# A change to a kernel

A Trainium2 kernel in raw Bass. Each change is traced through the code before it is run; then its result is given, and at the end why.

## The inputs

From the reference program:

~~~python
kernel_name = 'mk_decoder_postln_d1_seqx_r4_689a29'
~~~

The reference program's inputs, by name, type and shape:

~~~text
x: float32 [8, 256, 512]
fside_S2_0: float32 [256]
ctx_2048: float32 [8, 256, 512]
L0_attn_q1_w: float32 [512, 512]
L0_attn_k1_w: float32 [512, 512]
L0_attn_q2_w: float32 [512, 512]
L0_attn_k2_w: float32 [512, 512]
L0_attn_v_w: float32 [512, 512]
L0_attn_o_w: float32 [512, 512]
L0_attn_lambda_param: float32 [16]
L0_xattn_k: float32 [32, 512]
L0_ffn_w1: float32 [1365, 512]
L0_ffn_w3: float32 [1365, 512]
L0_ffn_w2: float32 [512, 1365]
~~~

## The kernel

This version passes the check below. Parts that the changes do not touch are left out, as marked.

~~~python
from contextlib import ExitStack
import numpy as np
import concourse.bass as bass
from concourse import mybir
F32 = mybir.dt.float32
F16 = mybir.dt.float16
I32 = mybir.dt.int32
ALU = mybir.AluOpType
ACT = mybir.ActivationFunctionType
AX = mybir.AxisListType.X
RMAX = bass.bass_isa.ReduceOp.max
RADD = bass.bass_isa.ReduceOp.add
ds = bass.ds
P = 128
B, S, D = 8, 256, 512
H, HD = 16, 32
KC = D // P
SB = S // P
PER_BLK = P // HD
NBLK = H // PER_BLK
FILTERS, CH = 32, 8
HID = 1365
HC = -(-HID // P)
WCOLS = KC * HC * P
EPS = 1e-5
EXP_MASK = 0x7F800000
RSQRT_SEED = 1597463007.0
Y2_SCALE = 1024.0
G_SCALE = 2.0 ** -24
CX, CQ1, CK1, CQ2, CK2, CV, CO, CK, CLAM = range(9)
NMAX = 9
def wait(eng, sem, value):
    if not (isinstance(value, int) and value <= 0):
        eng.wait_ge(sem, value)
def wait_alone(eng, sem, value, passed):
    if not (isinstance(value, int) and value <= 0):
        eng.wait_ge(sem, value)
        if not isinstance(value, int):
            eng.sem_inc(passed, 1)
class Chain:
    def __init__(self, eng, sem, base=0, passed=None):
        self.eng, self.sem, self.base, self.passed, self.n = eng, sem, base, passed, 0
    def then(self, ins):
        self.n += 1
        ins.then_inc(self.sem, 1)
        wait_alone(self.eng, self.sem, self.base + self.n, self.passed)
RSQRT_STEPS = 1 + 1 + 3 * 4
def rsqrt(chain, eng, out, var, tmp, which=slice(None)):
    safe, square = (x[:, which] for x in tmp)
    chain.then(eng.tensor_scalar(safe, var, EPS, None, ALU.add))
    chain.then(eng.tensor_scalar(out.bitcast(I32), safe.bitcast(I32), -0.5, RSQRT_SEED, ALU.mult, ALU.add))
    for _ in range(3):
        chain.then(eng.tensor_tensor(square, out, out, ALU.mult))
# ... lines 54 to 59 stand in the diff
def x_part(k):
    return slice(k * X_PART, (k + 1) * X_PART)
def weight_hi(act, t, staged, i):
    act.activation(t["w"](0, i), staged, ACT.Copy, scale=t["scale"][:, CQ1 + i:CQ1 + i + 1]).then_inc(t["w_hi_ready"], 1)
def weight_lo(dve, t, staged, i):
    dve.wait_ge(t["w_hi_ready"], i + 1)
    dve.scalar_tensor_tensor(out=t["w"](1, i), in0=staged, scalar=t["scale"][:, CQ1 + i:CQ1 + i + 1],
                             in1=t["w"](0, i), op0=ALU.mult, op1=ALU.subtract).then_inc(t["w_lo_ready"], 1)
def prepare(nc, t, d):
    with ExitStack() as ctx:
        sb = lambda name, shape, dt: ctx.enter_context(nc.sbuf_tensor(name, shape, dt))
        sem = lambda name: ctx.enter_context(nc.semaphore(name))
        w_stage = sb("w_stage", [P, EARLY, KC * D], F32)
        staged = lambda i: w_stage[:, i, :] if i < EARLY else t["late_stage"](i)
        x_stage = sb("x_stage", [P, B * KC * S], F32)
        filt = sb("filt", [FILTERS, D + P], F32)
        filt_halves = sb("filt_halves", [FILTERS, 2, D + P], F16)
        lam = sb("lam", [P, H], F32)
        part_max = sb("part_max", [P, NMAX], F32)
        x_max = sb("x_max", [P, X_PIECES], F32)
        maxima = sb("maxima", [P, NMAX], F32)
        pow2 = sb("pow2", [P, NMAX], F32)
        tmp = sb("prep_tmp", [P, 4], F32)
        w_loaded = [sem(f"w_loaded{i}") for i in range(6)]
        x_loaded = [sem(f"x_all_loaded{k}") for k in range(X_PIECES)]
        x_piece = lambda k: slice(k * (B * KC * S // X_PIECES), (k + 1) * (B * KC * S // X_PIECES))
        filt_loaded, lam_loaded = sem("filt_loaded"), sem("lam_loaded")
        max_ready, all_max, scaled = sem("max_ready"), sem("all_max"), sem("scales_ready")
        prep_chain = sem("prep_chain")
        filt_hi_ready, filt_lo_ready, filt_stored = sem("filt_hi_ready"), sem("filt_lo_ready"), sem("filt_stored")
        ident_zero, ident_ready = sem("ident_zero"), sem("ident_ready")
        block = ctx.enter_context(nc.Block())
        @block.sync
        def _(sp):
            sp.dma_start(filt[:], d["filt"]).then_inc(filt_loaded, 16)
            sp.dma_start(lam[:], d["lam"].rearrange("(o h) -> o h", o=1).broadcast_to([P, H])).then_inc(lam_loaded, 16)
            for k in range(X_PIECES):
# ... lines 97 to 104 left out
        def _(pool):
# ... lines 106 to 113 left out
        def _(act):
# ... lines 115 to 121 left out
        def _(dve):
            ch = Chain(dve, prep_chain)
# ... lines 124 to 128 left out
            ch.then(dve.tensor_scalar(part_max[:, CLAM:CLAM + 1], part_max[:, CLAM:CLAM + 1], 1.0, None, ALU.add))
# ... lines 130 to 139 left out
            ch.then(dve.tensor_scalar(pow2[:].bitcast(I32), maxima[:].bitcast(I32), EXP_MASK, None, ALU.bitwise_and))
# ... lines 141 to 147 left out
            ch.then(dve.tensor_tensor(tmp[:, 0:1], un[:, CX:CX + 1], un[:, CX:CX + 1], ALU.mult))
            ch.then(dve.tensor_tensor(tmp[:, 2:3], un[:, CQ1:CQ1 + 1], un[:, CK1:CK1 + 1], ALU.mult))
            ch.then(dve.tensor_tensor(tmp[:, 3:4], un[:, CQ2:CQ2 + 1], un[:, CK2:CK2 + 1], ALU.mult))
            ch.then(dve.tensor_scalar(t["score_scale"][:], tmp[:, 2:4], tmp[:, 0:1], float(HD) ** -0.5, ALU.mult, ALU.mult))
            ch.then(dve.tensor_tensor(tmp[:, 1:2], un[:, CX:CX + 1], un[:, CLAM:CLAM + 1], ALU.mult))
            ch.then(dve.tensor_tensor(tmp[:, 2:3], un[:, CV:CV + 1], un[:, CO:CO + 1], ALU.mult))
            ch.then(dve.tensor_tensor(t["attn_unscale"][:], tmp[:, 1:2], tmp[:, 2:3], ALU.mult))
# ... lines 155 to 175 left out
PIECES = 3 * HC
# ... lines 177 to 189 left out
def attention(nc, t, d):
    with ExitStack() as ctx:
        sb = lambda name, shape, dt: ctx.enter_context(nc.sbuf_tensor(name, shape, dt))
        sem = lambda name: ctx.enter_context(nc.semaphore(name))
# ... lines 194 to 203 left out
        ratio = sb("ratio", [P, 4, SB], F32)
# ... lines 205 to 214 left out
        moments = sb("moments", [P, SB, 2], F32)
        rstd = sb("rstd", [P, SB], F32)
        nt = [sb(f"newton{k}", [P, SB], F32) for k in range(2)]
# ... lines 218 to 234 left out
        rstd_chain, y1_ready, yT_done, yT_ready = sem("rstd_chain"), sem("y1_ready"), sem("yT_done"), sem("yT_ready")
# ... lines 236 to 251 left out
        def steps(eng, step, drain):
# ... lines 253 to 263 left out
        def _(sp):
# ... lines 265 to 270 left out
            def load_ctx(c):
                wait(sp, cmax_done, c - 2)
# ... lines 273 to 335 left out
        def _(pe):
# ... lines 337 to 342 left out
            def step(b, par, now, before):
# ... lines 344 to 346 left out
                for slot in range(H):
                    if now["attend"]:
# ... lines 349 to 351 left out
                        wait(pe, exp_done, b * H + slot - 1)
# ... lines 353 to 357 left out
                    if now["project"] and slot % 2 == 0:
                        blk, w_at = slot // 4, slot % 4
                        wait(pe, qk_lo, n * PAIRS + slot // 2 if now["attend"] else slot // 2 - 3)
# ... lines 361 to 374 left out
                    if now["attend"] and slot == V_SECOND:
                        if now["close"]:
                            wait(pe, yT_ready, m * 2)
# ... lines 378 to 380 left out
                    if now["close"] and slot in O_SLOTS:
                        s = O_SLOTS.index(slot)
# ... lines 383 to 395 left out
                    if now["close"] and slot in YT_SLOTS:
                        k = YT_SLOTS.index(slot)
# ... lines 398 to 410 left out
                    if (at := lagging(b, par, slot, PV_LAG, now)) is not None and at[1] % PER_BLK == PER_BLK - 1:
# ... lines 412 to 415 left out
                        wait(pe, o_whole_ready, q * NBLK + blk)
# ... lines 417 to 427 left out
                    if (at := lagging(b, par, slot, TR_LAG, now)) is not None:
                        q, h, _ = at
                        pe.wait_ge(mix_done, q * H + h + 1)
                        wait(pe, mixedT_ready, q * H + h)
# ... lines 432 to 506 left out
        def _(act):
            def load_scale(name, at):
                reg = act.alloc_register(name)
                act.reg_load(reg, at.bitcast(I32))
# ... lines 511 to 513 left out
            def split_x(n, par, k):
                act.wait_ge(xT_loaded, n * 16)
                wait(act, v_done, (n - 1) * SB)
                act.activation(x_hi[:, par, x_part(k)], xT[:, par, x_part(k)], ACT.Copy, scale=x_scale).then_inc(x_hi_ready, 1)
            def step(b, par, now, before):
                n, m = b + 1, b - 1
                for slot in range(H):
                    if before == PREPARE and slot == 0:
                        act.wait_ge(t["w_lo_ready"], 6)
                    if now["attend"]:
                        act.wait_ge(bias_ready, b * H + slot + 1)
                        wait(act, mix_done, b * H + slot - 3)
# ... lines 526 to 531 left out
                    if (at := lagging(b, par, slot, TR_LAG, now)) is not None:
                        q, h, _ = at
                        act.wait_ge(tr_done, q * H + h + 1)
                        act.copy(mixedT[:, h % PER_BLK, :, :], ps_t[:]).then_inc(mixedT_ready, 1)
                    if now["project"] and slot % 2 == 0:
                        blk, w = slot // 4, slot // 2 % 2
                        act.wait_ge(qk_done, n * PAIRS + slot // 2 + 1)
                        if w == 0:
                            wait(act, stacked, (n * NBLK + blk - 1) * COPIES * 16)
                        act.copy(qk[:, blk % 2, 0:4:2, w, :], pair_sum(slot, now)[:]).then_inc(qk_hi, 1)
                    if (at := lagging(b, par, slot, PV_LAG, now)) is not None and at[1] % PER_BLK == PER_BLK - 1:
                        q, h, _ = at
# ... lines 544 to 546 left out
                    if (at := lagging(b, par, slot, O_HI_LAG, now)) is not None and at[1] % PER_BLK == PER_BLK - 1:
                        q, h, _ = at
# ... lines 549 to 551 left out
                    if now["project"] and slot == V_FIRST:
                        act.wait_ge(v_done, n * SB + 1)
                        wait(act, pv_done, (n - 1) * NBLK)
# ... lines 555 to 558 left out
                    if now["close"] and slot in YT_SLOTS:
                        k = YT_SLOTS.index(slot)
# ... lines 561 to 566 left out
                    if before is None and slot in LATE_HI_SLOTS:
                        i = EARLY + LATE_HI_SLOTS.index(slot)
                        weight_hi(act, t, t["late_stage"](i), i)
                    if now["project"] and slot in X_HI_SLOTS:
                        split_x(n + 1, par, X_HI_SLOTS.index(slot))
# ... lines 572 to 593 left out
        def _(pool):
            def step(b, par, now, before):
                m = b - 1
                for slot in range(H):
                    if (at := lagging(b, par, slot, SPREAD_LAG, now)) is not None and at[1] % PER_BLK == PER_BLK - 1:
                        q, h, _ = at
# ... lines 600 to 606 left out
                    if (at := lagging(b, par, slot, O_LO_LAG, now)) is not None and at[1] % PER_BLK == PER_BLK - 1:
                        q, h, _ = at
# ... lines 609 to 611 left out
                    if now["close"] and slot == STATS_SLOTS[-1]:
                        wait_alone(pool, moments_done, (m + 1) * SB, passed)
                        rsqrt(Chain(pool, rstd_chain, m * RSQRT_STEPS, passed), pool, rstd[:], moments[:, :, 1], nt)
# ... lines 615 to 624 left out
        def _(dve):
# ... lines 626 to 628 left out
            def ctx_scale():
                dve.wait_ge(ctx_all_done, 1)
                ch = Chain(dve, ctx_chain)
                pow2, unscale, scale = ctx_pow2[:, 0:1], ctx_pow2[:, 1:2], t["ctx_scal"][:, 0:1]
                ch.then(dve.tensor_scalar(unscale, ps_g[:, P:P + 1], 1e-30, None, ALU.max))
                ch.then(dve.tensor_scalar(pow2.bitcast(I32), unscale.bitcast(I32), EXP_MASK, None, ALU.bitwise_and))
# ... lines 635 to 639 left out
            def weight_limits():
                mean, limit, scal = t["w_mean"], t["limit"], t["ffn_scal"]
                dve.wait_ge(wall_done, 1)
                ch = Chain(dve, limit_chain)
                ch.then(dve.tensor_scalar(mean[:], ps_p[:, 0, 0:3], float(np.float32(1.0 / (HID * D))), None, ALU.mult))
# ... lines 645 to 650 left out
            def split_x(n, par, k):
                dve.wait_ge(x_hi_ready, n * 2 + k + 1)
                wait(dve, v_done, (n - 1) * SB)
                dve.scalar_tensor_tensor(out=x_lo[:, par, x_part(k)], in0=xT[:, par, x_part(k)], scalar=t["scale"][:, CX:CX + 1],
                                         in1=x_hi[:, par, x_part(k)], op0=ALU.mult, op1=ALU.subtract).then_inc(x_lo_ready, 1)
            def step(b, par, now, before):
                n, m = b + 1, b - 1
                for slot in range(H):
# ... lines 659 to 665 left out
                    if inverse is not None:
                        q, h, _ = inverse
# ... lines 668 to 673 left out
                    if inverse is not None:
                        q, h, _ = inverse
                        dve.wait_ge(inv_done, q * H + h + 1)
                        dve.scalar_tensor_tensor(out=ratio[:, h % 4], in0=sums[:, h % 4, 0], scalar=t["neg_lam"][:, h:h + 1],
# ... lines 678 to 682 left out
                    if (at := lagging(b, par, slot, MIX_LAG, now)) is not None:
                        q, h, _ = at
                        dve.wait_ge(ratio_ready, q * H + h + 1)
                        wait(dve, tr_done, q * H + h - 1)
                        for s in range(SB):
                            ins = dve.scalar_tensor_tensor(out=mixed[:, h % 2, s, :], in0=probs[:, h % 4, 1, s, :], scalar=ratio[:, h % 4, s:s + 1],
                                                           in1=probs[:, h % 4, 0, s, :], op0=ALU.mult, op1=ALU.add)
                        ins.then_inc(mix_done, 1)
                    if (at := lagging(b, par, slot, O_LAG, now)) is not None and at[1] % PER_BLK == PER_BLK - 1:
                        q, h, _ = at
                        blk = h // PER_BLK
                        dve.wait_ge(inv_rows_ready, q * NBLK + blk + 1)
                        wait(dve, o_lo_ready, q * NBLK + blk)
                        dve.scalar_tensor_tensor(out=o_whole[:], in0=ps_o[:, 0:S], scalar=t["scale"][:, CLAM:CLAM + 1], in1=inv_rows[:],
                                                 op0=ALU.mult, op1=ALU.mult).then_inc(o_whole_ready, 1)
                    if now["close"] and slot in STATS_SLOTS:
                        s = STATS_SLOTS.index(slot)
                        dve.wait_ge(resid_done, m * SB + s + 1)
                        dve.bn_stats(stats[:, s, :], resid[:, s, :]).then_inc(stats_done, 1)
                    if now["close"] and slot in RESID_SLOTS:
                        s = RESID_SLOTS.index(slot)
                        dve.wait_ge(proj_done, m * SB + s + 1)
                        if s == 0:
                            dve.wait_ge(rows_loaded, (m + 1) * 16)
                            if isinstance(b, int):
                                wait(dve, y1_ready, m * SB)
                        dve.scalar_tensor_tensor(out=resid[:, s, :], in0=ps_g[:], scalar=t["attn_unscale"][:, 0:1],
                                                 in1=x_rows[:, s, :], op0=ALU.mult, op1=ALU.add).then_inc(resid_done, 1)
                    if now["project"] and slot in SUM_SLOTS:
                        k = SUM_SLOTS.index(slot)
                        dve.wait_ge(chunk_loaded, (n + 1) * 16)
                        dve.tensor_reduce(t["w_sums"][:, ds(n, 1), k:k + 1], w_chunk[:, k:k + 1, :].unsqueeze(1), AX, ALU.add,
                                          apply_absolute_value=True).then_inc(chunk_summed, 1)
                    if now["close"] and slot in STATS_SLOTS:
                        s = STATS_SLOTS.index(slot)
                        wait_alone(dve, stats_done, m * SB + s + 1, passed)
                        dve.bn_aggr(moments[:, s, :], stats[:, s, :]).then_inc(moments_done, 1)
                    if now["close"] and slot in Y1_SLOTS:
                        s = Y1_SLOTS.index(slot)
                        dve.wait_ge(rstd_chain, (m + 1) * RSQRT_STEPS)
                        if isinstance(b, int):
                            wait(dve, yT_done, (m - 1) * 2)
                            wait(dve, y1_stored, (m - 1) * 16)
                        dve.tensor_scalar(y1[:, 1 - par, s, :], resid[:, s, :], moments[:, s, 0:1], rstd[:, s:s + 1],
                                          ALU.subtract, ALU.mult).then_inc(y1_ready, 1)
                    if before is None and slot in LATE_LO_SLOTS:
                        i = EARLY + LATE_LO_SLOTS.index(slot)
                        weight_lo(dve, t, t["late_stage"](i), i)
                    if now["project"] and slot in X_LO_SLOTS:
                        split_x(n + 1, par, X_LO_SLOTS.index(slot))
                    if now == FIRST and slot in CTX_MAX_SLOTS:
                        ctx_maximum(CTX_MAX_SLOTS.index(slot))
# ... lines 735 to 742 left out
                    if now == LAST and slot == WSUM_SLOT:
                        dve.wait_ge(chunk_summed, 3 * B)
                        dve.tensor_reduce(wsum[:], t["w_sums"][:].rearrange("p b k -> p k b"), AX, ALU.add).then_inc(wsum_ready, 1)
                    if now == LAST and slot == LIMIT_SLOT:
                        weight_limits()
            def drain():
                m, last = B - 1, (B - 1) * H
                def mix(h):
                    dve.wait_ge(ratio_ready, last + h + 1)
                    dve.wait_ge(tr_done, last + h - 1)
                    for s in range(SB):
                        ins = dve.scalar_tensor_tensor(out=mixed[:, h % 2, s, :], in0=probs[:, h % 4, 1, s, :], scalar=ratio[:, h % 4, s:s + 1],
                                                       in1=probs[:, h % 4, 0, s, :], op0=ALU.mult, op1=ALU.add)
# ... lines 756 to 764 left out
                mix(14)
                h = H - 1
                dve.wait_ge(exp_done, last + H)
                dve.reciprocal(inv[:, h % (2 * PER_BLK)], sums[:, h % 4]).then_inc(inv_done, 1)
                dve.wait_ge(inv_done, last + H)
                dve.scalar_tensor_tensor(out=ratio[:, h % 4], in0=sums[:, h % 4, 0], scalar=t["neg_lam"][:, h:h + 1],
                                         in1=inv[:, h % (2 * PER_BLK), 1], op0=ALU.mult, op1=ALU.mult).then_inc(ratio_ready, 1)
                mix(15)
                output(2)
                output(3)
                dve.wait_ge(rows_loaded, B * 16)
                dve.wait_ge(y1_ready, m * SB)
                for s in range(SB):
                    dve.wait_ge(proj_done, m * SB + s + 1)
                    src = ps_s[:, 1].rearrange("p a n -> p (a n)") if s == 0 else ps_g[:]
                    dve.scalar_tensor_tensor(out=resid[:, s, :], in0=src, scalar=t["attn_unscale"][:, 0:1],
                                             in1=x_rows[:, s, :], op0=ALU.mult, op1=ALU.add).then_inc(resid_done, 1)
                for s in range(SB):
                    dve.wait_ge(resid_done, m * SB + s + 1)
                    dve.bn_stats(stats[:, s, :], resid[:, s, :]).then_inc(stats_done, 1)
                for s in range(SB):
                    dve.wait_ge(stats_done, m * SB + s + 1)
                    dve.bn_aggr(moments[:, s, :], stats[:, s, :]).then_inc(moments_done, 1)
                dve.wait_ge(moments_done, B * SB)
                rsqrt(Chain(dve, drain_chain), dve, rstd[:], moments[:, :, 1], nt)
                dve.wait_ge(yT_done, (m - 1) * 2)
                dve.wait_ge(y1_stored, (m - 1) * 16)
                for s in range(SB):
                    dve.tensor_scalar(y1[:, 1, s, :], resid[:, s, :], moments[:, s, 0:1], rstd[:, s:s + 1],
                                      ALU.subtract, ALU.mult).then_inc(y1_ready, 1)
            steps(dve, step, drain)
GROUPS = KC * B
PAIRS_B = B // 2
UNITS = FILTERS * PAIRS_B
TOKENS = 2 * CH
ROWS = FILTERS // 2
TILE_UNITS = 4 * PAIRS_B
# ... lines 802 to 812 stand in the diff
        sem = lambda name: ctx.enter_context(nc.semaphore(name))
        ident, ternary, limit, scal, toep, ctx_cols, piece = (
            t[k] for k in ("ident", "ternary", "limit", "ffn_scal", "toep", "ctx_cols", "piece"))
        gate_rows = [rows.rearrange("p (b n) -> p b n", n=D) for rows in t["gate_rows"]]
        toep_loaded, cols_loaded, gate_rows_loaded, piece_loaded = (
            t[k] for k in ("toep_loaded", "cols_loaded", "gate_rows_loaded", "piece_loaded"))
        prod = sb("prod", [P, 2, GROUPS, CH, CH], F32)
        prod_hi = sb("prod_hi", [P, 2, GROUPS, CH, CH], F16)
        prod_lo = sb("prod_lo", [P, 2, GROUPS, CH, CH], F16)
        gated = sb("gated", [P, GATED, D], F32)
        pick = sb("pick", [P, 2, 4 * CH], F32)
        same = sb("same", [P, P // CH], F32)
        skip = sb("skip", [P, ROWS], F32)
        skip_mix = sb("skip_mix", [P, P], F32)
        y1_rows = sb("y1_tok", [P, 2, D], F32)
        ctx_rows = sb("ctx_tok", [P, 2, D], F32)
        gate_in = sb("gate_in", [P, D], F32)
        spread = sb("spread", [P, D], F32)
        stats = sb("stats2", [P, 2, 2, 6], F32)
        moments = sb("moments2", [P, 2, 2, 2], F32)
        rstd = sb("rstd2", [P, 2, 2], F32)
        nt = [sb(f"newton2_{k}", [P, 2, 2], F32) for k in range(2)]
        y2 = sb("y2", [P, Y2_BUFS, 2, D], F32)
        y2_hi = sb("y2_hi", [P, 2, KC, 2 * P], F16)
        y2_lo = sb("y2_lo", [P, 2, KC, 2 * P], F16)
        th = sb("th", [P, 2, S], F32)
        act_h1 = sb("act_h1", [P, 2, S], F32)
        g = sb("g", [P, 2, S], F32)
        g_hi = sb("g_hi", [P, 4, S], F16)
        g_lo = sb("g_lo", [P, 4, S], F16)
        sign = sb("sign", [P, D], F16)
        below = sb("below", [P, 2, D], F16)
        ps_c = ctx.enter_context(nc.psum_tensor("ps_c", [P, 2, D], F32))
        ps_r = ctx.enter_context(nc.psum_tensor("ps_r", [P, D], F32))
        ps_f = ctx.enter_context(nc.psum_tensor("ps_f", [P, D], F32))
# ... lines 848 to 854 stand in the diff
            sem("prod_ready"), sem("hi_ready"), sem("lo_ready"), sem("conv_done"), sem("gated_done"), sem("sums_done"))
        mix_ready, gate_in_ready, u_done, u_copied, z_ready, y1s_ready = (
            sem("skip_mix_ready"), sem("gate_in_ready"), sem("u_done"), sem("u_copied"), sem("z_ready"), sem("y1s_ready"))
        resid_done, stats_done, moments_done, rstd_chain = sem("resid2_done"), sem("stats2_done"), sem("moments2_done"), sem("rstd2_chain")
        y2_ready, y2T_done, y2_hi_ready, y2_lo_ready = sem("y2_ready"), sem("y2T_done"), sem("y2_hi_ready"), sem("y2_lo_ready")
        h_done, th_ready, h1_ready, g_ready, g_hi_ready, g_lo_ready, y_done = (
            sem("h_done"), sem("th_ready"), sem("h1_ready"), sem("g_ready"), sem("g_hi_ready"), sem("g_lo_ready"), sem("y_done"))
        resid3_done, stats3_done, moments3_done, rstd3_chain, out_ready = (
            sem("resid3_done"), sem("stats3_done"), sem("moments3_done"), sem("rstd3_chain"), sem("out_ready"))
        block = ctx.enter_context(nc.Block())
        y1T = t["y1T"][:].rearrange("p q (c r s) -> p (q c r) s", c=KC // 2, r=2)
        half_groups = GROUPS // 2
        token_rows = lambda src, r: src[:, r * TOKENS:(r + 1) * TOKENS, :]
        def slots(step):
            for period in range(TILES + 3):
                for u in range(TILE_UNITS):
                    step(period, u, period * TILE_UNITS + u)
        def row_half(at, period, u):
            if u not in at:
                return None
            s = at.index(u)
# ... lines 876 to 882 stand in the diff
        @block.sync
        def _(sp):
            def load_toep(h):
                wait(sp, conv_done, (h - TOEP_SLOTS + 1) * PAIRS_B)
                sp.dma_start(toep[:, h % TOEP_SLOTS], d["toeplitz"][h].rearrange("a p n -> p a n")).then_inc(toep_loaded[h % TOEP_SLOTS], 16)
            def load_cols(h):
                wait(sp, prod_ready, 2 * (h - 1))
                sp.dma_start(ctx_cols[h % 2], d["ctxf"][h]).then_inc(cols_loaded[h % 2], 16)
            def load_gate_rows(h):
                wait(sp, gated_done, (h - 1) * PAIRS_B)
                sp.dma_start(t["gate_rows"][h % 2], gate_source(d, h)).then_inc(gate_rows_loaded[h % 2], 16)
            def load_rows(r):
                wait(sp, resid_done, r - 1)
                sp.dma_start(y1_rows[:, r % 2, :], token_rows(d["y1_rows"], r)).then_inc(rows_loaded[r % 2], 16)
                sp.dma_start(ctx_rows[:, r % 2, :], token_rows(d["ctx"], r)).then_inc(rows_loaded[r % 2], 16)
            def load_piece(p):
                wait(sp, ternary_done, p - PIECE_SLOTS + 1)
                c, k = p // 3, p % 3
                sp.dma_start(piece(p), d["wffn"][:, k, c * D:(c + 1) * D]).then_inc(piece_loaded[p % PIECE_SLOTS], 16)
            sp.dma_start(skip[:], d["skip"]).then_inc(skip_loaded, 16)
            load_rows(0)
            def step(period, u, n):
                if n < UNITS and u % PAIRS_B == 0:
                    h = n // PAIRS_B
                    if TOEP_SLOTS <= h + 2 < FILTERS:
                        load_toep(h + 2)
                    if h + 2 < FILTERS:
                        load_cols(h + 2)
                    if 2 <= h + 1 < FILTERS:
                        load_gate_rows(h + 1)
                if n < UNITS and u in W_AT:
                    r = 2 * period + W_AT.index(u) + 1
                    if r < ROWS:
                        load_rows(r)
                if PIECE_SLOTS <= n + PIECE_SLOTS - 1 < PIECES:
                    load_piece(n + PIECE_SLOTS - 1)
                if u == OUT_AT + 1 and 0 <= period - 2 < TILES:
# ... lines 920 to 928 stand in the diff
                h, bp = n // PAIRS_B, n % PAIRS_B
                if bp == 0:
                    pe.wait_ge(toep_loaded[h % TOEP_SLOTS], 16 * (h // TOEP_SLOTS + 1))
                if bp % 2 == 0:
                    pe.wait_ge(lo_ready, 2 * h + bp // 2 + 1)
                wait(pe, gated_done, n - 1)
                for mb in range(KC):
                    cols = slice(2 * (bp * KC + mb), 2 * (bp * KC + mb) + 2)
                    for x, half in ((prod_hi, 0), (prod_hi, 1), (prod_lo, 0)):
                        ins = pe.matmul(ps_c[:, n % 2, mb * P:D], x[:, h % 2, cols].rearrange("p g i j -> p (g i j)"),
                                        toep[:, h % TOEP_SLOTS, half, 0:D - mb * P],
                                        start=(mb == 0 and x is prod_hi and half == 0), stop=(mb == KC - 1 and x is prod_lo), skip_group_check=True)
                ins.then_inc(conv_done, 1)
            def sum_gated(h):
                if h == 0:
                    pe.wait_ge(const_chain, CONSTS)
                pe.wait_ge(gated_done, (h + 1) * PAIRS_B)
                if h % 2 == 0:
                    wait(pe, resid_done, h // 2)
                for bp in range(PAIRS_B):
                    n = h * PAIRS_B + bp
                    ins = pe.matmul(ps_r[bp * 32:bp * 32 + 32, :], pick[:, h % 2, :], gated[:, n % GATED, :],
                                    start=(h % 2 == 0), stop=(h % 2 == 1), skip_group_check=True)
                ins.then_inc(sums_done, 1)
            def skip_product(r):
                pe.wait_ge(gate_in_ready, r + 1)
                pe.wait_ge(mix_ready, r + 1)
                wait(pe, y2_lo_ready, r - 1)
                pe.matmul(ps_f[:], skip_mix[:], gate_in[:], start=True, stop=True, skip_group_check=True).then_inc(u_done, 1)
            def y2_transposes(r):
                pe.wait_ge(y2_ready, r + 1)
                wait(pe, u_copied, min(r + 2, ROWS))
                wait(pe, y2_lo_ready, r)
                for c in range(KC):
                    ins = pe.matmul(ps_f[:, c * P:c * P + P], y2[:, r // 2 % Y2_BUFS, r % 2, c * P:c * P + P], ident[:],
                                    start=True, stop=True, is_transpose=True, skip_group_check=True)
                ins.then_inc(y2T_done, 1)
            def hidden(k, c):
                n = k * HC + c
# ... lines 968 to 971 left out
                wait(pe, g_ready, n - 1)
# ... lines 973 to 978 left out
            def down(k, c):
                n = k * HC + c
# ... lines 981 to 983 left out
                if c == 0:
                    wait(pe, resid3_done, 2 * k)
                for s in range(2):
                    for half, x in enumerate((g_hi, g_lo)):
                        ins = pe.matmul(ps_y[:, s, :], x[:, n % 4, s * P:s * P + P], ternary[:, c, 2, :],
                                        start=(c == 0 and half == 0), stop=(c == HC - 1 and half == 1), skip_group_check=True)
                    if c == HC - 1:
                        ins.then_inc(y_done, 1)
            def step(period, u, n):
                if n < UNITS:
                    conv(n)
                if u % PAIRS_B == SUM_AT and 0 <= n // PAIRS_B - 1 < FILTERS:
                    sum_gated(n // PAIRS_B - 1)
                if n < UNITS and u in U_AT:
                    skip_product(2 * period + U_AT.index(u))
                if (r := row_half(Y2T_AT, period, u)) is not None:
                    y2_transposes(r)
                if (at := chunk_at(n, DOWN_LAG)) is not None:
# ... lines 1002 to 1006 left out
        def _(act):
            def split(h, half):
                act.wait_ge(prod_ready, 2 * h + half + 1)
                wait(act, conv_done, (h - 1) * PAIRS_B)
                at = slice(half * half_groups, (half + 1) * half_groups)
                act.copy(prod_hi[:, h % 2, at], prod[:, h % 2, at]).then_inc(hi_ready, 1)
            def below_limit(p):
                k = p % 3
                act.wait_ge(piece_loaded[p % PIECE_SLOTS], 16 * (p // PIECE_SLOTS + 1))
                wait(act, below_done, p)
                act.activation(sign[:], piece(p), ACT.Sign, bias=limit[:, 1, k:k + 1], scale=-1.0).then_inc(sign_done, 1)
                act.wait_ge(sign_done, p + 1)
                wait(act, ternary_done, p - 1)
                act.activation(below[:, p % 2, :], sign[:], ACT.Relu).then_inc(below_done, 1)
            def u_copy(r):
                act.wait_ge(u_done, r + 1)
                wait(act, y1s_ready, r)
                act.copy(spread[:], ps_f[:]).then_inc(u_copied, 1)
            def y2_split(r):
                k, s = r // 2, r % 2
                act.wait_ge(y2T_done, r + 1)
                wait(act, h_done, (k - 1) * HC)
                act.activation(y2_hi[:, k % 2, :, s * P:s * P + P], ps_f[:].rearrange("p (c s) -> p c s", c=KC), ACT.Copy,
                               scale=Y2_SCALE).then_inc(y2_hi_ready, 1)
            def tanh(k, c):
                n = k * HC + c
                act.wait_ge(h_done, n + 1)
                wait(act, h1_ready, n - 1)
                act.activation(th[:, n % 2, :], ps_h[:, n % 2, 0, :], ACT.Tanh, scale=tanh_scale).then_inc(th_ready, 1)
            def g_split(k, c):
                n = k * HC + c
                act.wait_ge(g_ready, n + 1)
                act.copy(g_hi[:, n % 4, :], g[:, n % 2, :]).then_inc(g_hi_ready, 1)
            def step(period, u, n):
                if (at := chunk_at(n, 1)) is not None:
                    g_split(*at)
                if (r := row_half(Y2_HI_AT, period, u)) is not None:
                    y2_split(r)
                if n < UNITS and u in U_COPY_AT:
                    u_copy(2 * period + U_COPY_AT.index(u))
                if n < PIECES:
                    below_limit(n)
                if u % PAIRS_B < 2 and n // PAIRS_B + 1 < FILTERS:
                    split(n // PAIRS_B + 1, u % PAIRS_B)
                if (at := chunk_at(n, 0)) is not None:
                    tanh(*at)
            split(0, 0)
            split(0, 1)
            tanh_scale = act.alloc_register("tanh_scale")
            act.reg_load(tanh_scale, scal[0:1, 0:1].bitcast(I32))
            slots(step)
        @block.gpsimd
        def _(pool):
            def low(h, half):
                pool.wait_ge(hi_ready, 2 * h + half + 1)
                wait(pool, conv_done, (h - 1) * PAIRS_B)
                at = slice(half * half_groups, (half + 1) * half_groups)
                pool.tensor_tensor(prod_lo[:, h % 2, at], prod[:, h % 2, at], prod_hi[:, h % 2, at], ALU.subtract).then_inc(lo_ready, 1)
            def skip_input(r):
                wait(pool, u_done, r)
                pool.tensor_scalar(skip_mix[:].rearrange("p (g i) -> p g i", i=CH), same[:].unsqueeze(2).broadcast_to([P, P // CH, CH]),
                                   skip[:, r:r + 1], None, ALU.mult).then_inc(mix_ready, 1)
                pool.wait_ge(rows_loaded[r % 2], 32 * (r // 2 + 1))
                pool.tensor_tensor(gate_in[:], y1_rows[:, r % 2, :], ctx_rows[:, r % 2, :], ALU.mult).then_inc(gate_in_ready, 1)
            def skip_gate(r):
                pool.wait_ge(u_copied, r + 1)
                pool.tensor_tensor(spread[:], spread[:], ctx_rows[:, r % 2, :], ALU.mult).then_inc(z_ready, 1)
            def add_skip(r):
                pool.wait_ge(z_ready, r + 1)
                pool.tensor_tensor(y1_rows[:, r % 2, :], y1_rows[:, r % 2, :], spread[:], ALU.add).then_inc(y1s_ready, 1)
# ... lines 1077 to 1093 stand in the diff
                    add_skip(2 * period + Y1S_AT.index(u))
                if u % PAIRS_B < 2 and n // PAIRS_B + 1 < FILTERS:
                    low(n // PAIRS_B + 1, u % PAIRS_B)
            low(0, 0)
            low(0, 1)
            pool.wait_ge(const_chain, CONSTS)
            pool.wait_ge(skip_loaded, 16)
            slots(step)
        @block.vector
        def _(dve):
            def product(h, half):
                wait(dve, lo_ready, 2 * (h - 2) + half + 1)
                dve.wait_ge(cols_loaded[h % 2], 16 * (h // 2 + 1))
                at = slice(half * half_groups, (half + 1) * half_groups)
                cols = ctx_cols[h % 2].rearrange("p (g j) -> p g j", j=CH)[:, at]
                dve.tensor_tensor(prod[:, h % 2, at], y1T[:, at, h * CH:(h + 1) * CH].unsqueeze(3).broadcast_to([P, half_groups, CH, CH]),
                                  cols.unsqueeze(2).broadcast_to([P, half_groups, CH, CH]), ALU.mult).then_inc(prod_ready, 1)
            def gate(n):
                h, bp = n // PAIRS_B, n % PAIRS_B
                dve.wait_ge(conv_done, n + 1)
                if bp == 0:
                    dve.wait_ge(gate_rows_loaded[h % 2], 16 * (h // 2 + 1))
                if n >= GATED:
                    dve.wait_ge(sums_done, (n - GATED) // PAIRS_B + 1)
                dve.tensor_tensor(gated[:, n % GATED, :], ps_c[:, n % 2, :], gate_rows[h % 2][:, bp, :], ALU.mult).then_inc(gated_done, 1)
            def ternary_of(p):
                c, k = p // 3, p % 3
                dve.wait_ge(below_done, p + 1)
                dve.scalar_tensor_tensor(out=ternary[:, c, k, :], in0=piece(p), scalar=limit[:, 0, k:k + 1],
                                         in1=below[:, p % 2, :], op0=ALU.is_gt, op1=ALU.subtract).then_inc(ternary_done, 1)
            def resid2_of(r):
                k, s = r // 2, r % 2
# ... lines 1126 to 1132 stand in the diff
                dve.bn_stats(stats[:, 0, s, :], y2[:, k % Y2_BUFS, s, :]).then_inc(stats_done, 1)
                dve.wait_ge(stats_done, r + 1)
# ... lines 1135 to 1141 stand in the diff
                k, s = r // 2, r % 2
                dve.wait_ge(y2_hi_ready, r + 1)
                at = (slice(None), k % 2, slice(None), slice(s * P, s * P + P))
                dve.scalar_tensor_tensor(out=y2_lo[at], in0=ps_f[:].rearrange("p (c s) -> p c s", c=KC), scalar=Y2_SCALE,
                                         in1=y2_hi[at], op0=ALU.mult, op1=ALU.subtract).then_inc(y2_lo_ready, 1)
            def act_of(k, c):
                n = k * HC + c
                dve.wait_ge(th_ready, n + 1)
                dve.scalar_tensor_tensor(out=act_h1[:, n % 2, :], in0=th[:, n % 2, :], scalar=1.0, in1=ps_h[:, n % 2, 0, :],
                                         op0=ALU.add, op1=ALU.mult).then_inc(h1_ready, 1)
            def g_low(k, c):
                n = k * HC + c
                dve.wait_ge(g_hi_ready, n + 1)
                dve.tensor_tensor(g_lo[:, n % 4, :], g[:, n % 2, :], g_hi[:, n % 4, :], ALU.subtract).then_inc(g_lo_ready, 1)
            def g_of(k, c):
                n = k * HC + c
                dve.wait_ge(h1_ready, n + 1)
                dve.scalar_tensor_tensor(out=g[:, n % 2, :], in0=act_h1[:, n % 2, :], scalar=G_SCALE, in1=ps_h[:, n % 2, 1, :],
                                         op0=ALU.mult, op1=ALU.mult).then_inc(g_ready, 1)
            def resid3_of(k):
                for s in range(2):
                    dve.wait_ge(y_done, 2 * k + s + 1)
                    dve.scalar_tensor_tensor(out=y2[:, k % Y2_BUFS, s, :], in0=ps_y[:, s, :], scalar=scal[:, 1:2], in1=y2[:, k % Y2_BUFS, s, :],
                                             op0=ALU.mult, op1=ALU.add).then_inc(resid3_done, 1)
            def stats3_of(k):
# ... lines 1167 to 1178 stand in the diff
                if 0 <= n - 1 < UNITS:
                    gate(n - 1)
                if u % PAIRS_B < 2 and n // PAIRS_B + 1 < FILTERS:
                    product(n // PAIRS_B + 1, u % PAIRS_B)
                if (at := chunk_at(n, 1)) is not None:
                    g_low(*at)
                if (r := row_half(Y2_LO_AT, period, u)) is not None:
                    y2_split(r)
                if (r := row_half(RESID_AT, period, u)) is not None:
                    resid2_of(r)
                if (r := row_half(Y2_AT, period, u)) is not None:
                    y2_of(r)
                if 0 <= n - TERNARY_LAG < PIECES:
                    ternary_of(n - TERNARY_LAG)
                if 2 <= period < TILES + 2 and u == RESID3_AT:
                    resid3_of(period - 2)
                if 2 <= period < TILES + 2 and u == RESID3_AT + 1:
                    stats3_of(period - 2)
                if 2 <= period < TILES + 2 and u == OUT_AT:
                    out_of(period - 2)
                if (at := chunk_at(n, 0)) is not None:
                    act_of(*at)
                    g_of(*at)
            product(0, 0)
            product(0, 1)
            ch = Chain(dve, const_chain)
            ch.then(dve.memset(pick[:], 0.0))
            for f in range(2):
                ch.then(dve.tensor_reduce(pick[:, f, :].rearrange("p (b f j) -> p b f j", b=2, f=2)[:, :, f, :],
                                          ident[:].rearrange("p (b i j) -> p b j i", b=2, i=CH), AX, ALU.add))
            ch.then(dve.tensor_reduce(same[:], ident[:].rearrange("p (g i) -> p g i", i=CH), AX, ALU.add))
            slots(step)
CONSTS = 4
def build(nc, d):
    t = {}
    with ExitStack() as ctx:
# ... lines 1215 to 1259 left out
def kernel(x, fside_S2_0, ctx_2048, L0_attn_q1_w, L0_attn_k1_w, L0_attn_q2_w, L0_attn_k2_w, L0_attn_v_w, L0_attn_o_w,
# ... lines 1261 to 1271 left out
    w1, w3 = (chunks(pad(f(w).T, HC * P, 1)).reshape(P, KC, HC, P).transpose(0, 2, 1, 3).reshape(P, WCOLS) for w in (L0_ffn_w1, L0_ffn_w3))
    w2 = chunks(pad(f(L0_ffn_w2).T, HC * P, 0)).reshape(P, WCOLS)
# ... lines 1274 to 1289 left out
~~~

## The check

Each version is built for the chip and then run in the instruction-level simulator with its race detector on. The run must end, and the outputs must be finite and agree with the reference within bounds. A version can fail by a data race, a semaphore race, a deadlock, NaN or inf, wrong values, a read of memory that it has not written, or a refusal by the build. The simulator fills memory that was never written with NaN and refuses most reads of bytes that still belong to an earlier tile. The race detector takes semaphore waits and drains, with what follows from them, as order. Queue order serves between TensorE's matmuls and transposes, except in the row-tile case below; on another engine it does not order a compute instruction's write after an earlier compute instruction's read, whatever the distance. It also counts as data races, when nothing orders them, two engines on one PSUM bank and 32-partition quadrant, reads included; two matmuls from different row tiles of one tiling mode into one bank and quadrant; and two Pool instructions in which different Q7 cores both read or both write the same 16 partitions, the cores being counted from each operand's start partition. A wait on an engine's compute instruction covers its earlier compute instructions. Most reads of SBUF or PSUM bytes last written under another tensor's name are refused, padding included.

## Change 1, to the kernel above

~~~diff
--- before.py
+++ after.py
@@ -54,6 +54,15 @@
         chain.then(eng.tensor_tensor(square, square, safe, ALU.mult))
         chain.then(eng.tensor_scalar(square, square, -0.5, 1.5, ALU.mult, ALU.add))
         chain.then(eng.tensor_tensor(out, out, square, ALU.mult))
+ROOT_STEPS = 2 + 3 * 2
+ROOT_SEED = RSQRT_SEED - float(2 ** 22 + 2 ** 30)
+def root_column(chain, eng, out, var, tmp):
+    neg_half, ratio = tmp
+    chain.then(eng.tensor_scalar(neg_half, var, EPS, -0.5, ALU.add, ALU.mult))
+    chain.then(eng.tensor_scalar(out.bitcast(I32), neg_half.bitcast(I32), -0.5, ROOT_SEED, ALU.mult, ALU.add))
+    for _ in range(3):
+        chain.then(eng.tensor_scalar(ratio, out, out, neg_half, ALU.mult, ALU.mult))
+        chain.then(eng.tensor_scalar(out, ratio, 1.5, out, ALU.add, ALU.mult))
 EARLY = 4
 X_PIECES = 4
 X_PART = KC * S // 2
@@ -802,11 +811,11 @@
 TILES = FILTERS // 4
 GATED = 6
 Y2_BUFS = 3
-HID_AT, DOWN_LAG = 5, 2
+HID_AT, HID_SLOTS, DOWN_LAG = 7, 13, 2
 TERNARY_LAG = 1
-W_AT, U_AT, U_COPY_AT, Z_AT, Y1S_AT = (1, 9), (2, 10), (3, 11), (4, 12), (5, 13)
-RESID_AT, Y2_AT, Y2T_AT, Y2_HI_AT, Y2_LO_AT = (10, 2), (12, 4), (13, 5), (13, 5), (14, 5)
-SUM_AT, RESID3_AT, OUT_AT = 1, 7, 11
+W_AT, U_AT, U_COPY_AT, Z_AT, Y1S_AT = (2, 10), (4, 12), (4, 12), (6, 14), (7, 15)
+RESID_AT, Y2_AT, Y2T_AT, Y2_HI_AT, Y2_LO_AT = (10, 2), (12, 4), (13, 5), (13, 5), (14, 6)
+SUM_AT, RESID3_AT, OUT_AT = 1, 5, 9
 def convolution_feed_forward(nc, t, d):
     with ExitStack() as ctx:
         sb = lambda name, shape, dt: ctx.enter_context(nc.sbuf_tensor(name, shape, dt))
@@ -848,7 +857,7 @@
         ps_h = ctx.enter_context(nc.psum_tensor("ps_h", [P, 2, 2, S], F32))
         ps_y = ctx.enter_context(nc.psum_tensor("ps_y", [P, 2, D], F32))
         rows_loaded = [sem(f"token_rows_loaded{k}") for k in range(2)]
-        skip_loaded, stored = sem("skip_loaded"), sem("stored")
+        skip_loaded, stored = sem("skip_loaded"), [sem(f"stored{k}") for k in range(2)]
         const_chain = sem("const_chain")
         sign_done, below_done, ternary_done = sem("sign_done"), sem("below_done"), sem("ternary_done")
         prod_ready, hi_ready, lo_ready, conv_done, gated_done, sums_done = (
@@ -876,7 +885,7 @@
             r = 2 * period + s if at[0] < at[1] else 2 * (period - s) + s
             return r if 0 <= r < ROWS else None
         def chunk_slot(k, c):
-            return (k + 1) * TILE_UNITS + HID_AT + (c * TILE_UNITS // HC if k < TILES - 1 else c)
+            return (k + 1) * TILE_UNITS + HID_AT + (c * HID_SLOTS // HC if k < TILES - 1 else c)
         chunk_of = {chunk_slot(k, c): (k, c) for k in range(TILES) for c in range(HC)}
         def chunk_at(n, lag):
             return chunk_of.get(n - lag)
@@ -920,9 +929,10 @@
                     k = period - 2
                     for s in range(2):
                         sp.wait_ge(out_ready, 2 * k + s + 1)
-                        sp.dma_start(token_rows(d["out"], 2 * k + s), y2[:, k % Y2_BUFS, s, :]).then_inc(stored, 16)
+                        sp.dma_start(token_rows(d["out"], 2 * k + s), y2[:, k % Y2_BUFS, s, :]).then_inc(stored[k % 2], 16)
             slots(step)
-            sp.wait_ge(stored, 32 * TILES)
+            for done in stored:
+                sp.wait_ge(done, 16 * TILES)
         @block.tensor
         def _(pe):
             def conv(n):
@@ -1077,17 +1087,18 @@
             def norm2(r):
                 pool.wait_ge(moments_done, r + 1)
                 s = r % 2
-                rsqrt(Chain(pool, rstd_chain, r * RSQRT_STEPS), pool, rstd[:, 0, s:s + 1], moments[:, 0, s, 1:2], [x[:, 0, s:s + 1] for x in nt])
+                root_column(Chain(pool, rstd_chain, r * ROOT_STEPS), pool, rstd[:, 0, s:s + 1], moments[:, 0, s, 1:2], [x[:, 0, s:s + 1] for x in nt])
             def norm3(k):
-                pool.wait_ge(moments3_done, 2 * k + 2)
-                rsqrt(Chain(pool, rstd3_chain, k * RSQRT_STEPS), pool, rstd[:, 1], moments[:, 1, :, 1], [x[:, 1] for x in nt])
+                for s in range(2):
+                    pool.wait_ge(moments3_done, 2 * k + s + 1)
+                    root_column(Chain(pool, rstd3_chain, (2 * k + s) * ROOT_STEPS), pool, rstd[:, 1, s:s + 1], moments[:, 1, s, 1:2], [x[:, 1, s:s + 1] for x in nt])
             def step(period, u, n):
+                if n < UNITS and u in W_AT:
+                    skip_input(2 * period + W_AT.index(u))
                 if (r := row_half(RESID_AT, period, u)) is not None:
                     norm2(r)
                 if u == RESID3_AT + 2 and 2 <= period < TILES + 2:
                     norm3(period - 2)
-                if n < UNITS and u in W_AT:
-                    skip_input(2 * period + W_AT.index(u))
                 if n < UNITS and u in Z_AT:
                     skip_gate(2 * period + Z_AT.index(u))
                 if n < UNITS and u in Y1S_AT:
@@ -1126,7 +1137,8 @@
                 dve.wait_ge(sums_done, 2 * r + 2)
                 dve.wait_ge(y1s_ready, r + 1)
                 wait(dve, y2T_done, r + 1 - 2 * Y2_BUFS)
-                wait(dve, stored, 32 * (k + 1 - Y2_BUFS))
+                if k >= Y2_BUFS:
+                    dve.wait_ge(stored[(k - Y2_BUFS) % 2], 32 * ((k - Y2_BUFS) // 2 + 1))
                 dve.scalar_tensor_tensor(out=y2[:, k % Y2_BUFS, s, :], in0=ps_r[:], scalar=t["conv_unscale"][:, 0:1], in1=y1_rows[:, s, :],
                                          op0=ALU.mult, op1=ALU.add).then_inc(resid_done, 1)
                 dve.wait_ge(resid_done, r + 1)
@@ -1135,7 +1147,7 @@
                 dve.bn_aggr(moments[:, 0, s, :], stats[:, 0, s, :]).then_inc(moments_done, 1)
             def y2_of(r):
                 k, s = r // 2, r % 2
-                dve.wait_ge(rstd_chain, (r + 1) * RSQRT_STEPS)
+                dve.wait_ge(rstd_chain, (r + 1) * ROOT_STEPS)
                 dve.tensor_scalar(y2[:, k % Y2_BUFS, s, :], y2[:, k % Y2_BUFS, s, :], moments[:, 0, s, 0:1], rstd[:, 0, s:s + 1],
                                   ALU.subtract, ALU.mult).then_inc(y2_ready, 1)
             def y2_split(r):
@@ -1167,12 +1179,11 @@
                 for s in range(2):
                     dve.wait_ge(resid3_done, 2 * k + s + 1)
                     dve.bn_stats(stats[:, 1, s, :], y2[:, k % Y2_BUFS, s, :]).then_inc(stats3_done, 1)
-                for s in range(2):
                     dve.wait_ge(stats3_done, 2 * k + s + 1)
                     dve.bn_aggr(moments[:, 1, s, :], stats[:, 1, s, :]).then_inc(moments3_done, 1)
             def out_of(k):
-                dve.wait_ge(rstd3_chain, (k + 1) * RSQRT_STEPS)
                 for s in range(2):
+                    dve.wait_ge(rstd3_chain, (2 * k + s + 1) * ROOT_STEPS)
                     dve.tensor_scalar(y2[:, k % Y2_BUFS, s, :], y2[:, k % Y2_BUFS, s, :], moments[:, 1, s, 0:1], rstd[:, 1, s:s + 1],
                                       ALU.subtract, ALU.mult).then_inc(out_ready, 1)
             def step(period, u, n):
~~~

### Trace

1. The diff, hunk by hunk.
 - `root_column`, `ROOT_STEPS` and `ROOT_SEED` are added; `rsqrt` stays.
 - Schedule constants move: `HID_AT` 7, new `HID_SLOTS` 13, `W_AT` to `Y1S_AT`, `Y2_LO_AT` second entry 6, `RESID3_AT` 5, `OUT_AT` 9.
 - `stored` becomes two semaphores.
 - `chunk_slot` spreads over 13 slots.
 - SP stores increment `stored[k % 2]`, and the final wait covers both.
 - Pool `norm2` and `norm3` use `root_column`, `norm3` per column; `skip_input` moves ahead of `norm2`.
 - `resid2_of` waits on `stored[(k - Y2_BUFS) % 2]`.
 - `y2_of`, `stats3_of` and `out_of` take new counts and interleaving.

2. Is the seed right? `neg_half` is -(v+eps)/2. As int32 it equals bits(v/2) - 2^31, and bits(v/2) = bits(v) - 2^23. Times -0.5 this gives 2^30 + 2^22 - bits(v)/2. Adding `RSQRT_SEED - float(2 ** 22 + 2 ** 30)` leaves RSQRT_SEED - bits(v)/2, the classic seed. For v = 1: -1.0905e9 gives 5.45e8, plus 5.195e8 is 1.0648e9, a float near 0.97. Rounding to fp32 costs about a hundred units in 1e9, which is harmless. `ratio` = y·y·(-v/2), then (ratio + 1.5)·y is a Newton step. Three steps take 3.4% to below fp32 resolution.

3. Operand legality. All operands are `[P, 1]` fp32 in SBUF. The Trainium skill's VectorE page takes a `[P, 1]` operand as a scalar and requires two to share a dtype; both are fp32 here. Pool already takes a pointer scalar in `skip[:, r:r + 1]`. The last step writes `out` while `out` is its own scalar, one element per partition, read before the write. Each instruction goes through `Chain.then`, which waits for its completion, so successive reads and reuse of `nt` on Pool are ordered.

4. Counts. `ROOT_STEPS = 2 + 3 * 2` = 8, and the body issues 2 + 6 = 8. `norm2(r)` runs 8r+1..8r+8; `y2_of` waits 8(r+1). `norm3` uses base (2k+s)·8; `out_of` waits (2k+s+1)·8. For k = 7, s = 1 both reach 128. Attention keeps `rsqrt` with 14.

5. Interleaved `stats3_of`: could a column be read early? Each s does bn_stats, a wait for 2k+s+1, then bn_aggr into `moments[:, 1, s]`. `norm3` waits `moments3_done` at 2k+s+1 for that column. `out_of(k)` at s = 0 touches only column 0, whose bn_stats and bn_aggr are behind the chain. Rewriting `stats[:, 1, s]` and `moments[:, 1, s]` for k+1 comes after later DVE waits such as `dve.wait_ge(h1_ready, n + 1)`, which cover earlier DVE instructions. Pool rewrites `rstd[:, 1, s]` after `moments3_done` of k+1, which covers `out_of(k)`.

6. `stored` split. Tile k stores twice, 32 on parity k%2; four tiles each give 128 = 16·8. `resid2_of` for k = 3 waits `stored[0]` ≥ 32, tile 0; for k = 7 it waits `stored[0]` ≥ 96, tiles 0, 2, 4. Can tile k-1, of the same parity, add early? It stores in period k+1, u = 10, after `out_ready` from DVE's u = 9, behind both waits of tile k (u = 10 of period k, u = 2 of k+1). Tile k-2, which can now be in flight, uses the other semaphore. The target is therefore the full total of its contributors.

7. Chunk slots. c·13//11 gives 0,1,2,3,4,5,7,8,9,10,11, distinct; chunk 10 sits at u = 2 of the next period. Its `down` runs at u = 4, and `resid3_of` follows at u = 5, requiring `g_low` from u = 3. The last tile ends at slot 145, `down` at 147 = period 9, u = 3, before `RESID3_AT`. The next tile's `down(k+1, 0)` is at u = 9, after DVE's u = 5. `ternary` piece 32 is made at slot 33; `hidden(0, 10)` is at 34. No PE step outruns a DVE step placed behind it.

8. Token rows, Pool order, middle period p. At u = 2 `skip_input(2p)` needs `u_done` 2p, from u = 12 of p-1, and rows loaded by SP at u = 10 of p-1 after `resid_done` 2p-1. At u = 4 PE runs `skip_product(2p)` and ACT `u_copy(2p)`; u = 6 `skip_gate`; u = 7 `norm3` then `add_skip(2p)`; u = 10 `resid2_of(2p)`. Odd rows: load at u = 2 after `resid_done` 2p, input u = 10, product and copy u = 12, gate u = 14, add u = 15, resid u = 2 next. The last, r = 15, ends at slot 127, still under `UNITS` = 128. At u = 2, does putting `skip_input` ahead of `norm2(2p-1)` make a cycle? Its inputs date from the previous period, so no.

9. `ps_f` is shared by product and transposes. `skip_product(2p+1)` at u = 12 waits `y2_lo_ready` 2p, whose last writer is `y2_split(2p-1)`, now at DVE u = 6. `y2_transposes(2p-1)` at u = 5 needs `u_copied` 2p+1, from ACT u = 4. `y2_transposes(2p)` at u = 13 needs 2p+2, from u = 12. ACT's u = 4 copy waits a PE instruction at the same u that depends only on Pool u = 2 and DVE u = 14 of p-1. The PSUM page's collision warning is met: each ACT and DVE read of this bank is behind a semaphore before PE writes, and DVE's read follows `y2_hi_ready`.

10. `hidden(k, 0)` at u = 7 of period k+1 follows `y2_lo` at u = 6; its own wait lines are left out. `y2_hi` of tile k at u = 13 waits `h_done` (k-1)·HC, last issued at u = 2 of that period. The wait remains true to the buffer k%2.

11. SP at u = 10: `load_rows(2p+2)` waits DVE's `resid2_of(2p)`, which itself waits tile p-3, stored a period before; the stores for p-2 come afterwards, wanted only later. `load_rows` overwrites slot r%2 after `resid_done` r-1, behind `y1s_ready`, so Pool's earlier reads of `ctx_rows` are covered.

12. Weighing. No fault stands. The riskiest new access is the `y2` rewrite with tile p-2's stores in flight; `dve.wait_ge(stored[(k - Y2_BUFS) % 2], ...)` closes it. The forecast is a pass, with residual doubt in the left-out hidden lines.

Verdict before the run: it passes the check (chance of passing: 88 in 100).

### Result

The version passed the check. It also gave the right result on a Trainium2 chip.

## Why change 1 passed

A near version failed with a semaphore race:

~~~text
SemaphoreRace: DVE (I-16398) waits for semaphore $192 stored >= 160, which can be met by SP (I-9162) (incremented it to 144), SP (I-9164) (incremented it to 160) and also by SP (I-9189) (incremented it to 176), SP (I-9191) (incremented it to 192): on hardware the wait may pass after either.
~~~

From that version to this one:

~~~diff
--- before.py
+++ after.py
@@ -858,5 +858,5 @@
         ps_y = ctx.enter_context(nc.psum_tensor("ps_y", [P, 2, D], F32))
         rows_loaded = [sem(f"token_rows_loaded{k}") for k in range(2)]
-        skip_loaded, stored = sem("skip_loaded"), sem("stored")
+        skip_loaded, stored = sem("skip_loaded"), [sem(f"stored{k}") for k in range(2)]
         const_chain = sem("const_chain")
         sign_done, below_done, ternary_done = sem("sign_done"), sem("below_done"), sem("ternary_done")
@@ -930,7 +930,8 @@
                     for s in range(2):
                         sp.wait_ge(out_ready, 2 * k + s + 1)
-                        sp.dma_start(token_rows(d["out"], 2 * k + s), y2[:, k % Y2_BUFS, s, :]).then_inc(stored, 16)
+                        sp.dma_start(token_rows(d["out"], 2 * k + s), y2[:, k % Y2_BUFS, s, :]).then_inc(stored[k % 2], 16)
             slots(step)
-            sp.wait_ge(stored, 32 * TILES)
+            for done in stored:
+                sp.wait_ge(done, 16 * TILES)
         @block.tensor
         def _(pe):
@@ -1137,5 +1138,6 @@
                 dve.wait_ge(y1s_ready, r + 1)
                 wait(dve, y2T_done, r + 1 - 2 * Y2_BUFS)
-                wait(dve, stored, 32 * (k + 1 - Y2_BUFS))
+                if k >= Y2_BUFS:
+                    dve.wait_ge(stored[(k - Y2_BUFS) % 2], 32 * ((k - Y2_BUFS) // 2 + 1))
                 dve.scalar_tensor_tensor(out=y2[:, k % Y2_BUFS, s, :], in0=ps_r[:], scalar=t["conv_unscale"][:, 0:1], in1=y1_rows[:, s, :],
                                          op0=ALU.mult, op1=ALU.add).then_inc(resid_done, 1)
~~~

The riskiest place is `resid2_of`. It overwrites `y2[:, k % Y2_BUFS, s, :]` while a later tile's output stores may be in flight.

In the near version every store increments one `stored`, and k = 7 waits for 32·(7 + 1 − 3) = 160, meaning tiles 0 to 4. The message shows tile 4's increments (144, 160) and tile 5's (176, 192) both able to meet that wait. `OUT_AT` = 9 puts `out_of(5)` ahead of `resid2_of(14)` at u = 10 of period 7, so SP may issue tile 5 before that wait passes.

For k = 3 to 6, SP's `load_rows(2k + 2)`, issued before those stores, waits for `resid2_of(2k)`. At k = 7, r would be 16 and `if r < ROWS` skips it. That is likely why the message names 160.

With `stored[k % 2]`, k = 7 waits for `stored[0]` ≥ 96: tiles 0, 2 and 4. Tile 5 adds to `stored[1]`. Tile 6 stores only after `out_of(6)`, which follows both waits of tile 7 on DVE.

The message supplies the rule. The Trainium skill's DMA page gives the hardware reason: DMAs sharing a semaphore can fill each other's count.

The trace in hindsight. The forecast was right. Step 6 decided it: the `stored` targets are full totals for their parity, and the next same-parity tile is stored behind both waits.

Step 11 is too general: "SP at u = 10: `load_rows(2p+2)` waits DVE's `resid2_of(2p)`" fails at p = 7, where r = 16 and `ROWS` = 16, so no load is issued. That exception is where tile 5 can be in flight; step 6 covers it with the second semaphore.

Steps 7 and 10 touched `hidden`, whose wait lines are partly left out; the passing run settles that doubt for this version.

To carry over. When a schedule change lets a later DMA store be issued before a wait on an earlier one, check whether both increment the waited semaphore. Check the last trips too, where a guard such as `if r < ROWS` may drop the load whose wait kept them apart.
